# A change to a kernel

A Trainium2 kernel in raw Bass for eight cores. Each change is traced through the code before it is run; then its result is given, and at the end why.

## The inputs

From the reference program:

~~~python
kernel_name = 'mk_macaron_d1_jaxref_1024_ad44dd'
def setup_inputs(seed: int = 0):
    np.random.seed(seed)
    _w = jnp.asarray
    def _L0_attn_setup():
        import jax, jax.numpy as jnp
        import numpy as np
        EMBED_DIM = 1024
        NUM_HEADS = 16
        D_K = EMBED_DIM // NUM_HEADS
        MAX_LEN = 1024
        BATCH = 4
        SEQ = 1024
        key = jax.random.key(seed)
        ks = jax.random.split(key, 6)
        s = 1.0 / np.sqrt(EMBED_DIM)
        return {'x': jax.random.normal(ks[0], (BATCH, SEQ, EMBED_DIM), jnp.float32), 'Wq': jax.random.normal(ks[1], (EMBED_DIM, EMBED_DIM), jnp.float32) * s, 'bq': jnp.zeros((EMBED_DIM,), jnp.float32), 'Wk': jax.random.normal(ks[2], (EMBED_DIM, EMBED_DIM), jnp.float32) * s, 'bk': jnp.zeros((EMBED_DIM,), jnp.float32), 'Wv': jax.random.normal(ks[3], (EMBED_DIM, EMBED_DIM), jnp.float32) * s, 'bv': jnp.zeros((EMBED_DIM,), jnp.float32), 'Wo': jax.random.normal(ks[4], (EMBED_DIM, EMBED_DIM), jnp.float32) * s, 'bo': jnp.zeros((EMBED_DIM,), jnp.float32), 'rel_table': jax.random.normal(ks[5], (2 * MAX_LEN - 1, D_K), jnp.float32)}
    _L0_attn_in = _L0_attn_setup()
    def _L0_ffn_setup():
        import jax, jax.numpy as jnp
        import numpy as np
        DM = 1024
        NEXPERTS = 32
        EXPERTSETS = 4
        EXPERTSIZE = 32
        BATCH, SEQ = (4, 2048)
        key = jax.random.key(seed)
        k0, k1, k2, k3 = jax.random.split(key, 4)
        scale = 0.02
        x = jax.random.normal(k0, (BATCH, SEQ, DM), jnp.float32)
        controller = jax.random.normal(k1, (DM, NEXPERTS, EXPERTSETS), jnp.float32) * scale
        f1 = jax.random.normal(k2, (DM, NEXPERTS, EXPERTSETS, EXPERTSIZE), jnp.float32) * scale
        bias = jnp.zeros((NEXPERTS, EXPERTSETS, EXPERTSIZE), jnp.float32)
        f2 = jax.random.normal(k3, (NEXPERTS, EXPERTSETS, EXPERTSIZE, DM), jnp.float32) * scale
        return {'x': x, 'controller': controller, 'f1': f1, 'bias': bias, 'f2': f2}
    _L0_ffn_in = _L0_ffn_setup()
    _d = {
        "L0_attn_x": _L0_attn_in["x"],
        "L0_attn_Wq": _L0_attn_in["Wq"],
        "L0_attn_bq": _L0_attn_in["bq"],
        "L0_attn_Wk": _L0_attn_in["Wk"],
        "L0_attn_bk": _L0_attn_in["bk"],
        "L0_attn_Wv": _L0_attn_in["Wv"],
        "L0_attn_bv": _L0_attn_in["bv"],
        "L0_attn_Wo": _L0_attn_in["Wo"],
        "L0_attn_bo": _L0_attn_in["bo"],
        "L0_attn_rel_table": _L0_attn_in["rel_table"],
        "L0_ffn_controller": _L0_ffn_in["controller"],
        "L0_ffn_f1": _L0_ffn_in["f1"],
        "L0_ffn_bias": _L0_ffn_in["bias"],
        "L0_ffn_f2": _L0_ffn_in["f2"],
    }
    _x0 = _d["L0_attn_x"]
    _d["L0_attn_x"] = jax.random.normal(jax.random.fold_in(jax.random.key(seed), 1), (8, 2048, 1024), dtype=_x0.dtype)
    del _x0
    return _d
~~~

## The kernel

This version passes the check below. Parts that the changes do not touch are left out, as marked.

~~~python
import numpy as np
from contextlib import ExitStack
import concourse.bass as bass
import concourse.mybir as mybir
from concourse.bass_utils import run_bass_kernel_spmd
from concourse.ap import AP
F32 = mybir.dt.float32
AF = mybir.ActivationFunctionType
ALU = mybir.AluOpType
AX = mybir.AxisListType
S = 2048
DM = 1024
NPAIR = 8
NT = 16
NES = 128
TG = 32
FF = 32
# ... lines 18 to 44 stand in the diff
XNT = 2304
WB = XNT + 8192
QB = WB + 6144
GB = QB + 12288
SB0 = GB + 4096
XB = SB0 + 8192
YB = XB + 4096
OB = YB + 8192
BVA = OB + 1024
# ... lines 54 to 62 left out
LNB = RZB + 4
assert LNB + 4 * 16 <= SCRW
XLB = SB0
XNB = XB
NU = 16 * NPAIR
# ... lines 68 to 74 left out
def tbase(m):
    return NPAIR_TC * (m // 16) + sum(len(tchunks(k)) for k in range(m % 16))
# ... lines 77 to 87 left out
def rbase(n, hf):
    k = (n // 16) * sum(nred(q) for q in range(16)) + sum(nred(q) for q in range(n % 16))
    return k + (2 * len(segs(n % 16, 0)) if hf else 0)
def build_nc():
# ... lines 92 to 96 left out
    wot = nc.dram_tensor("wot", [DM, DM], F32, kind="ExternalInput").ap()
# ... lines 98 to 100 left out
    borep = nc.dram_tensor("borep", [128, DM], F32, kind="ExternalInput").ap()
    gttd = nc.dram_tensor("gttd", [128, 4095], F32, kind="ExternalInput").ap()
    ctrlc = nc.dram_tensor("ctrlc", [128, 1024], F32, kind="ExternalInput").ap()
    f1r = nc.dram_tensor("f1r", [DM, NES * FF], F32, kind="ExternalInput").ap()
# ... lines 105 to 110 left out
    xs1 = nc.dram_tensor("xs1", [S, DM], F32).ap()
    xs2 = nc.dram_tensor("xs2", [S, DM], F32).ap()
    aofm = nc.dram_tensor("aofm", [DM, S], F32).ap()
# ... lines 114 to 116 left out
    with ExitStack() as stack:
        SCR = stack.enter_context(nc.sbuf_tensor("SCR", [128, SCRW], F32))
        IDENT = stack.enter_context(nc.sbuf_tensor("IDENT", [128, 128], F32))
        TIE4 = stack.enter_context(nc.sbuf_tensor("TIE4", [128, 128], F32))
# ... lines 121 to 123 left out
        PS = stack.enter_context(nc.psum_tensor("PS", [128, 4096], F32))
        SB = SCR[:, :].tensor
        PSB = PS[:, :].tensor
        MKB = MASK[:, :].tensor
        def scr(lo, hi, p0=0, p1=128):
            return SCR[p0:p1, lo:hi]
        def sem(name):
            return stack.enter_context(nc.semaphore(name))
        def sems(name, n):
            return [sem(name + str(k)) for k in range(n)]
        ld, gm, cl = sem("ld"), sem("gm"), sem("cl")
        hx = sems("hx", 4)
        s_hbn, s_hmv, s_hln, s_hrd, s_h = sem("s_hbn"), sem("s_hmv"), sem("s_hln"), sem("s_hrd"), sem("s_h")
        s_hT, s_he, s_lg, s_ta, s_mx, s_pm, s_pT, s_pb = (
            sem("s_hT"), sem("s_he"), sem("s_lg"), sem("s_ta"), sem("s_mx"), sem("s_pm"), sem("s_pT"), sem("s_pb"))
        f1l, s_dp, s_da, s_dd, s_f1 = sems("f1l", 2), sem("s_dp"), sem("s_da"), sem("s_dd"), sem("s_f1")
# ... lines 140 to 148 stand in the diff
        s_xt, s_xe, xw, wl, xl = sem("s_xt"), sem("s_xe"), sems("xw", 4), sems("wl", 2), sems("xl", 2)
        s_nb, s_pq, s_qe, s_vp, s_ve = sem("s_nb"), sem("s_pq"), sem("s_qe"), sem("s_vp"), sem("s_ve")
        s_tb, s_te, gs, ps = sem("s_tb"), sem("s_te"), sems("gs", 4), sems("ps", 2)
        s_ct, s_mn, s_xp, s_tr = sem("s_ct"), sem("s_mn"), sem("s_xp"), sem("s_tr")
        ex, s_dg, s_pv, s_rc, s_rr = sems("ex", 2), sem("s_dg"), sem("s_pv"), sem("s_rc"), sem("s_rr")
        s_rz, s_oc, s_om, ow = sem("s_rz"), sem("s_oc"), sem("s_om"), sems("ow", 2)
# ... lines 155 to 175 stand in the diff
            for j in range(32):
                for b, done in ((0, s_ia), (1, s_id)):
# ... lines 178 to 184 stand in the diff
            for k in range(8):
                e.wait_ge(iw[k], 16 * 8 * (l + 1))
            for t in range(4):
                sp_inter(e, l, t)
            for t in range(NT):
                if t + 4 < NT:
                    e.wait_ge(s_cb, 16 * l + t + 1)
# ... lines 192 to 203 stand in the diff
                e.dma_start(out=AP(SB, WB + 3072 * (p % 2) + 1024 * n, [[SCRW, 128], [128, 8], [1, 128]]),
                            in_=AP(wt.tensor, 128 * p, [[DM, 128], [128 * DM, 8], [1, 128]])).then_inc(wl[p % 2], 16)
        def sp_chunk(e, ci):
            e.dma_start(out=AP(SB, XNT + 4096 * (ci % 2), [[SCRW, 128], [512, 8], [1, 512]]),
                        in_=AP(xnt.tensor, 512 * (ci % 4), [[S, 128], [128 * S, 8], [1, 512]])).then_inc(xl[ci % 2], 16)
        def sp_pos(e, n):
            q = n % 16
            j0, j1 = jwin(q)
            gn = tbase(n + 1)
            for g in range(gn - len(tchunks(q)), gn):
                e.wait_ge(gs[g % 4], 16 * (g // 4 + 1))
            if n >= 2:
                e.wait_ge(s_tr, 2 * (n - 1))
            e.dma_start(out=AP(SB, SB0 + 4096 * (n % 2) + j0, [[SCRW, 128], [2048, 2], [1, j1 - j0]]),
                        in_=AP(gsl.tensor, (n % 3) * 256 * QW + 127,
                               [[QW - 1, 128], [128 * QW, 2], [1, j1 - j0]])).then_inc(ps[n % 2], 16)
        def sp_exchange(e, n):
            e.wait_ge(s_tr, 2 * (n + 1))
            if n >= 2:
                e.wait_ge(s_pv, n - 1)
            for d in (1, 3):
                for a in range(4):
                    c = (a + d) % 4
                    e.dma_start(out=AP(SB, SCRW * 32 * c + YB + 4096 * (n % 2) + 512 * a, [[SCRW, 32], [2048, 2], [1, 512]]),
                                in_=AP(SB, SCRW * 32 * a + XB + 512 * c,
                                       [[SCRW, 32], [2048, 2], [1, 512]])).then_inc(ex[n % 2], 16)
        def sp_attn(e):
            for k in range(4):
                e.wait_ge(so0[k], 64)
            for t in range(NT):
# ... lines 234 to 243 left out
                e.dma_start(out=scr(XLB + 1024 * (t % 4), XLB + 1024 * (t % 4) + 1024),
                            in_=xs1[128 * t:128 * (t + 1), :]).then_inc(lt[t % 4], 16)
            for c in range(4):
                e.wait_ge(s_xe, 4 * (c + 1))
                e.dma_start(out=AP(xnt.tensor, 512 * c, [[S, 128], [128 * S, 8], [1, 512]]),
                            in_=AP(SB, XNT + 4096 * (c % 2), [[SCRW, 128], [512, 8], [1, 512]])).then_inc(xw[c], 16)
            for c in range(4):
                e.wait_ge(xw[c], 16)
# ... lines 252 to 286 stand in the diff
                        in_=scr(OB + 512 * (k % 2), OB + 512 * (k % 2) + 512)).then_inc(ow[k % 2], 16)
        def pool_attn(e):
            for n in range(NU):
                e.wait_ge(s_tr, 2 * (n + 1))
                if n >= 2:
                    e.wait_ge(s_pv, n - 1)
                for d in (0, 2):
                    for a in range(4):
                        c = (a + d) % 4
                        i = e.tensor_copy(AP(SB, SCRW * 32 * c + YB + 4096 * (n % 2) + 512 * a,
                                             [[SCRW, 32], [2048, 2], [1, 512]]),
                                          AP(SB, SCRW * 32 * a + XB + 512 * c, [[SCRW, 32], [2048, 2], [1, 512]]))
# ... lines 299 to 309 stand in the diff
            e.wait_ge(s_he, 16 * l + t + 1)
            if t == 0:
                e.wait_ge(cl, 16 * (l + 1))
# ... lines 313 to 327 stand in the diff
            if m == 0:
                e.wait_ge(s_pb, 16 * l + 2 * k + 2)
            if d >= 2:
                if d % 2 == 0:
                    e.wait_ge(s_da, 32 * l + d // 2)
                else:
                    e.wait_ge(s_dd, 32 * l + d // 2)
            for t in (2 * k, 2 * k + 1):
# ... lines 336 to 343 stand in the diff
            if k == 0:
                e.wait_ge(f1l[m % 2], 16 * (4 * l + m // 2 + 1))
                e.wait_ge(s_da, 32 * l + 4 * (m + 1))
# ... lines 347 to 355 stand in the diff
        def pe_f2(e, l, j):
            if j % 4 == 0:
                e.wait_ge(s_in, 8 * l + j // 4 + 1)
# ... lines 359 to 361 left out
            if j >= 2:
                e.wait_ge(s_ia, 32 * l + j - 1)
                e.wait_ge(s_id, 32 * l + j - 1)
# ... lines 365 to 372 stand in the diff
            e.wait_ge(il[t % 4], 16 * (4 * l + t // 4 + 1))
            if t == 0:
                e.wait_ge(s_ia, 32 * (l + 1))
                e.wait_ge(s_id, 32 * (l + 1))
            if t >= 4:
                e.wait_ge(s_res, 16 * l + t - 3)
# ... lines 379 to 396 stand in the diff
                        pe_dispatch(e, l, m, k)
                    if m >= 1:
                        pe_f1(e, l, m - 1, k)
            for j in range(32):
                pe_f2(e, l, j)
            for t in range(NT):
                pe_combine(e, l, t)
        def pe_content(e, n, hf):
            p, q = n // 16, n % 16
            for b in range(2):
                for h in range(2):
                    i = e.matmul(PS[:, 1024 * h + 512 * b:1024 * h + 512 * b + 512],
# ... lines 409 to 414 left out
        def pe_table(e, m, k):
            p, q = m // 16, m % 16
            o, wd = tchunks(q)[k][1]
            g = tbase(m) + k
# ... lines 419 to 421 left out
            for h in range(2):
                i = e.matmul(PS[:, 2048 + 512 * h:2048 + 512 * h + wd],
# ... lines 424 to 431 left out
        def pe_vblock(e, v):
            p, ci, b = v // 16, v // 4, v % 4
            for m in range(8):
                x0 = XNT + 4096 * (ci % 2) + 512 * m + 128 * b
                w0 = WB + 3072 * (p % 2) + 2048 + 128 * m
                i = e.matmul(PS[:, 3072:3200], scr(x0, x0 + 128), scr(w0, w0 + 128), start=(m == 0), stop=(m == 7))
            i.then_inc(s_vp, 1)
        def pe_qk(e, ci, w, m0, m1, out):
            p = ci // 4
            for m in range(m0, m1):
                w0 = WB + 3072 * (p % 2) + 1024 * w + 128 * m
                x0 = XNT + 4096 * (ci % 2) + 512 * m
# ... lines 444 to 460 left out
        def pe_attn(e):
# ... lines 462 to 487 left out
            for n in range(NU):
# ... lines 489 to 491 left out
                if n >= 1:
                    e.wait_ge(s_mn, rbase(n, 0))
# ... lines 494 to 498 left out
                if n >= 1 and v < 16 * NPAIR:
# ... lines 500 to 503 left out
                    if n >= 2:
                        e.wait_ge(s_om, n - 1)
                    pe_vblock(e, v)
                pe_table_at(e, n, 1)
                e.wait_ge(s_mn, rbase(n, 1))
                pe_content(e, n, 1)
                pe_table_at(e, n, 2)
                if proj:
# ... lines 512 to 517 left out
                    pe_qk(e, ci, s // 2, 4 * (s % 2), 4 * (s % 2) + 4, PS[:, 3584:4096])
                pe_table_at(e, n, 3)
                if n >= 1:
                    if v < 16 * NPAIR:
                        e.wait_ge(s_ve, v + 1)
                    elif n >= 2:
# ... lines 524 to 599 stand in the diff
                k = 2 * (j % 4) + 1
# ... lines 601 to 609 stand in the diff
                                       ALU.mult, ALU.add).then_inc(s_res, 1)
        def dve_scores(e, n, hf):
            q, r = n % 16, rbase(n, hf)
# ... lines 613 to 617 left out
            for k, (a, b, far) in enumerate(sg):
                for h in range(2):
                    st = SB0 + 4096 * (n % 2) + 2048 * h
                    mn = MNB + 4 * h + 8 * (n % 2)
                    acc = scr(mn + off + k, mn + off + k + 1)
                    if off + k:
                        e.wait_ge(s_mn, r + 2 * k + h - 1)
# ... lines 625 to 627 left out
                    pc = PS[:, 1024 * h + a - 1024 * hf:1024 * h + b - 1024 * hf]
                    if far:
                        fc = FCB + 2 * (n % 3) + h
                        e.tensor_scalar(scr(st + a, st + b), pc, scr(fc, fc + 1), init, ALU.add, ALU.min,
                                        accum_out=acc).then_inc(s_mn, 1)
                    else:
                        e.tensor_tensor_reduce(scr(st + a, st + b), pc, scr(st + a, st + b), 1.0, init,
                                               ALU.add, ALU.min, acc).then_inc(s_mn, 1)
        def dve_turn(e, n, h):
# ... lines 637 to 640 left out
            e.transpose(AP(SB, XB + 2048 * h, [[SCRW, 128], [512, 4], [32, 16], [1, 32]]),
                        AP(SB, SB0 + 4096 * (n % 2) + 2048 * h,
                           [[SCRW, 128], [32, 4], [128, 16], [1, 32]])).then_inc(s_tr, 1)
        def dve_recip(e, n):
            z = ZB + 2 * (n % 2)
            e.reciprocal(scr(RZB + 2 * (n % 2), RZB + 2 * (n % 2) + 2), scr(z, z + 2)).then_inc(s_rc, 1)
            e.wait_ge(s_rc, n + 1)
# ... lines 648 to 656 stand in the diff
        def dve_v(e, v):
            p = v // 16
            v0 = QB + 6144 * (p % 2) + 4096 + 128 * (v % 16)
            e.wait_ge(s_vp, v + 1)
            e.tensor_tensor(scr(v0, v0 + 128), PS[:, 3072:3200], scr(BVA + 128 * p, BVA + 128 * p + 128),
                            ALU.add).then_inc(s_ve, 1)
        def dve_norm(e, t):
            x0 = XLB + 1024 * (t % 4)
            st = LNB + 16 * (t % 4)
            e.wait_ge(lt[t % 4], 16 * (t // 4 + 1))
            for k in range(2):
                e.bn_stats(scr(st + 6 * k, st + 6 * k + 6), scr(x0 + 512 * k, x0 + 512 * k + 512)).then_inc(s_bn, 1)
            e.wait_ge(s_bn, 2 * t + 2)
            e.bn_aggr(scr(st + 12, st + 14), scr(st, st + 12)).then_inc(s_mv, 1)
        def dve_xn(e, t):
            x0 = XLB + 1024 * (t % 4)
            st = LNB + 16 * (t % 4)
            xb = XNB + 1024 * (t % 4)
# ... lines 675 to 677 left out
            e.tensor_scalar(scr(xb, xb + 1024), scr(x0, x0 + 1024), scr(st + 12, st + 13), scr(st + 15, st + 16),
                            ALU.subtract, ALU.mult).then_inc(s_xn, 1)
        def dve_attn(e):
            dve_norm(e, 0)
            for t in range(NT + 4):
                if t + 1 < NT:
                    dve_norm(e, t + 1)
                if t < NT:
# ... lines 686 to 692 left out
            for n in range(NU):
                dve_scores(e, n, 0)
                if n >= 1 and n + 15 < 16 * NPAIR:
                    dve_v(e, n + 15)
                dve_scores(e, n, 1)
                dve_turn(e, n, 0)
                dve_turn(e, n, 1)
# ... lines 700 to 760 stand in the diff
            g = tbase(m) + k
            o, wd = tchunks(q)[k][1]
            e.wait_ge(s_tb, g + 1)
            if (q < 7 and k == len(tchunks(q)) - 1) or (q > 8 and k == 0):
                c = wd - 1 if q < 7 else 0
                e.activation(scr(FCB + 2 * (m % 3), FCB + 2 * (m % 3) + 2),
                             AP(PSB, 2048 + c, [[4096, 128], [512, 2]]), AF.Copy, scale=1.0)
            if g >= 4:
                e.wait_ge(gs[g % 4], 16 * (g // 4))
            gb = GB + 1024 * (g % 4)
            e.activation(AP(SB, gb, [[SCRW, 128], [512, 2], [1, wd]]),
                         AP(PSB, 2048, [[4096, 128], [512, 2], [1, wd]]),
                         AF.Copy, scale=1.0).then_inc(s_te, 1)
        def act_store(e, m, k):
            q = m % 16
            g = tbase(m) + k
            o, wd = tchunks(q)[k][1]
            e.wait_ge(s_te, g + 1)
            e.dma_start(out=AP(gsl.tensor, (m % 3) * 256 * QW + o, [[QW, 128], [128 * QW, 2], [1, wd]]),
                        in_=AP(SB, GB + 1024 * (g % 4), [[SCRW, 128], [512, 2], [1, wd]])).then_inc(gs[g % 4], 16)
        def act_table_at(e, n, pos, store):
            if n + 2 < NU:
# ... lines 783 to 788 left out
        def act_exp(e, n, h):
            st = SB0 + 4096 * (n % 2) + 2048 * h
# ... lines 791 to 796 left out
        def act_qk(e, ci, w, src):
# ... lines 798 to 802 left out
            if w == 0:
                e.activation(scr(dst, dst + 512), src, AF.Identity, bias=scr(NBQ + p, NBQ + p + 1),
                             scale=-0.125).then_inc(s_qe, 1)
            else:
                e.activation(scr(dst, dst + 512), src, AF.Identity, bias=scr(BKA + p, BKA + p + 1),
                             scale=1.0).then_inc(s_qe, 1)
# ... lines 809 to 812 left out
        def act_rstd(e, t):
            st = LNB + 16 * (t % 4)
            e.wait_ge(s_mv, t + 1)
            e.activation(scr(st + 14, st + 15), scr(st + 13, st + 14), AF.Ln, bias=EPS[:, 0:1],
                         scale=1.0).then_inc(s_ln, 1)
            e.wait_ge(s_ln, t + 1)
            e.activation(scr(st + 15, st + 16), scr(st + 14, st + 15), AF.Exp, scale=-0.5).then_inc(s_rd, 1)
        def act_attn(e):
            for t in range(4):
                act_rstd(e, t)
            for t in range(NT):
                c, b = t // 4, t % 4
                e.wait_ge(s_xt, t + 1)
                if b == 0 and c >= 2:
                    e.wait_ge(s_vp, 4 * (c - 1))
                    e.wait_ge(xw[c - 2], 16)
                e.activation(AP(SB, XNT + 4096 * (c % 2) + 128 * b, [[SCRW, 128], [512, 8], [1, 128]]),
                             PS[:, 1024 * (t % 2):1024 * (t % 2) + 1024], AF.Copy, scale=1.0).then_inc(s_xe, 1)
                if b == 3:
# ... lines 832 to 834 left out
                    act_qk(e, c, 0, PS[:, 3584:4096])
                    act_qk(e, c, 1, PS[:, 2048:2560])
# ... lines 837 to 840 left out
            for n in range(NU):
# ... lines 842 to 851 left out
                if p + 1 < NPAIR and s % 2 == 1:
                    act_qk(e, ci, s // 2, PS[:, 3584:4096])
                act_table_at(e, n, 3, False)
                if n >= 1:
                    act_ocopy(e, n - 1)
# ... lines 857 to 868 stand in the diff
                e.dma_start(out=IDENT[:, :], in_=identh[:, :]).then_inc(ld, 16)
                e.dma_start(out=TIE4[:, :], in_=tie4h[:, :]).then_inc(ld, 16)
                e.dma_start(out=MASK[:, :], in_=maskh[:, :]).then_inc(ld, 16)
                e.dma_start(out=F1B[:, :], in_=f1bt[:, :]).then_inc(ld, 16)
                sp_ffn(e, 0, x, xs1, so0)
                sp_attn(e)
                sp_ffn(e, 1, xs2, out, so1)
                for k in range(4):
                    e.wait_ge(so1[k], 64)
# ... lines 878 to 894 left out
            def _(e):
                e.wait_ge(ld, 64)
                e.wait_ge(gm, 1)
                act_ffn(e, 0, x, so0)
# ... lines 899 to 937 left out
~~~

## The check

Each version is built for the chip and then run in the instruction-level simulator with its race detector on. The run must end, and the outputs must be finite and agree with the reference within bounds. A version can fail by a data race, a semaphore race, a deadlock, NaN or inf, wrong values, a read of memory that it has not written, or a refusal by the build. The simulator fills memory that was never written with NaN and refuses most reads of bytes that still belong to an earlier tile. The race detector takes semaphore waits and drains, with what follows from them, as order. Queue order serves between TensorE's matmuls and transposes, except in the row-tile case below; on another engine it does not order a compute instruction's write after an earlier compute instruction's read, whatever the distance. It also counts as data races, when nothing orders them, two engines on one PSUM bank and 32-partition quadrant, reads included; two matmuls from different row tiles of one tiling mode into one bank and quadrant; and two Pool instructions in which different Q7 cores both read or both write the same 16 partitions, the cores being counted from each operand's start partition. A wait on an engine's compute instruction covers its earlier compute instructions. Most reads of SBUF or PSUM bytes last written under another tensor's name are refused, padding included.

## Change 1, to the kernel above

~~~diff
--- before.py
+++ after.py
@@ -18,27 +18,28 @@
 NG = 64
 QW = 2175
 SCRW = 56256
-HB = 0
-DT = 16384
-FW = 32768
-PB = 40960
-PTB = 45056
-CT = 47104
-HLN = 48128
-MXB = 48192
-XR = DT
-HTB = DT + 4096
-LGB = DT + 6144
+HB = (0, 37120)
+DT = (16384, 0)
+FW = ((32768, 36864), (33024, 28928))
+PB = (40960, 22784)
+PTB = (45056, 26880)
+CT = (47104, 54528)
+HLN = (48128, 55552)
+MXB = (48192, 55616)
+XR = (16384, 28928)
+HTB = (20480, 0)
+LGB = (22528, 2048)
 F2W = HB
-INB = HB + 12288
+INB = (HB[0] + 12288, HB[1] + 12288)
 ITS = DT
 XC = PB
-INTER = (DT + 8192, DT + 12288, FW, FW + 4096)
-assert MXB + 16 <= SCRW
-AOF = 0
-WOB = 16384
-XTO = 24576
-BOR = 26624
+INTER = tuple((DT[k] + 8192, DT[k] + 12288, FW[k][0], FW[k][1]) for k in range(2))
+HTP = ((0, 1024), (2048, 2048))
+LGP = ((2048, 2560), (3072, 3456))
+PTP = ((3072, 3584), (3584, 3712))
+WOB = 2304
+AOF = tuple(10496 + 2048 * p for p in range(5)) + (33024, 35072, 20736)
+BOR = 53504
 RT = 0
 RT0 = 896
 RTW = 2303
@@ -140,9 +141,9 @@
         s_fe, s_in, f2l, s_f2, s_ia, s_id = sem("s_fe"), sem("s_in"), sems("f2l", 12), sem("s_f2"), sem("s_ia"), sem("s_id")
         iw, il, cx = sems("iw", 8), sems("il", 4), sems("cx", 4)
         s_cb, s_res = sem("s_cb"), sem("s_res")
-        so0, so1, sa = sems("so0", 4), sems("so1", 4), sems("sa", 2)
+        so0, so1, sa = sems("so0", 4), sems("so1", 4), sems("sa", 4)
         gt, rt, wo = sem("gt"), sem("rt"), sem("wo")
-        oa, xt = sem("oa"), sems("xt", 2)
+        oa, xt = sem("oa"), sems("xt", 4)
         s_op, s_o1, s_o2 = sem("s_op"), sem("s_o1"), sem("s_o2")
         lt, s_bn, s_mv, s_ln, s_rd, s_xn = (
             sems("lt", 4), sem("s_bn"), sem("s_mv"), sem("s_ln"), sem("s_rd"), sem("s_xn"))
@@ -155,21 +156,34 @@
         def f2_count(l, j):
             return l * len(range(j % 12, 32, 12)) + j // 12 + 1
         def sp_ffn(e, l, src, dst, so):
-            if l == 1:
-                for k in range(2):
-                    e.wait_ge(sa[k], 16 * 8)
-            for t in range(NT):
-                if t == 2:
-                    e.dma_start(out=scr(CT, CT + 1024), in_=ctrlc[:, :]).then_inc(cl, 16)
-                if t >= 4:
-                    e.wait_ge(s_h, 16 * l + t - 3)
-                e.dma_start(out=scr(XR + 1024 * (t % 4), XR + 1024 * (t % 4) + 1024),
-                            in_=src[128 * t:128 * (t + 1), :]).then_inc(hx[t % 4], 16)
-            for m in range(8):
+            if l == 0:
+                for t in range(NT):
+                    if t == 2:
+                        e.dma_start(out=scr(CT[l], CT[l] + 1024), in_=ctrlc[:, :]).then_inc(cl, 16)
+                    if t >= 4:
+                        e.wait_ge(s_h, t - 3)
+                    e.dma_start(out=scr(XR[l] + 1024 * (t % 4), XR[l] + 1024 * (t % 4) + 1024),
+                                in_=src[128 * t:128 * (t + 1), :]).then_inc(hx[t % 4], 16)
+                sp_f1(e, l, 0)
+            else:
+                for t in range(NT):
+                    if t >= 1 and t + 3 < NT:
+                        e.wait_ge(s_h, 16 * l + t)
+                        e.wait_ge(sa[(t - 1) % 4], 16 * ((t - 1) // 4 + 1))
+                        sp_residual(e, t + 3)
+                    if t == NT - 1:
+                        e.wait_ge(s_op, NT)
+                        sp_f1(e, l, 0)
+                    e.wait_ge(s_o2, t + 1)
+                    e.dma_start(out=xs2[128 * t:128 * (t + 1), :],
+                                in_=scr(XR[l] + 1024 * (t % 4), XR[l] + 1024 * (t % 4) + 1024)).then_inc(sa[t % 4], 16)
+                e.wait_ge(s_h, 16 * (l + 1))
+                for k in range(4):
+                    e.wait_ge(sa[k], 64)
+            for m in range(1, 8):
                 if m >= 2:
                     e.wait_ge(s_f1, 64 * l + 8 * (m - 1))
-                e.dma_start(out=scr(FW + 4096 * (m % 2), FW + 4096 * (m % 2) + 4096),
-                            in_=f1r[128 * m:128 * (m + 1), :]).then_inc(f1l[m % 2], 16)
+                sp_f1(e, l, m)
             e.wait_ge(s_dp, 64 * (l + 1))
             for j in range(12):
                 sp_f2(e, l, j)
@@ -178,7 +192,7 @@
                     e.wait_ge(done, 32 * l + j + 1)
                     k = 2 * (j % 4) + b
                     e.dma_start(out=itb[256 * j + 128 * b:256 * j + 128 * b + 128, :],
-                                in_=scr(ITS + 1024 * k, ITS + 1024 * k + 1024)).then_inc(iw[k], 16)
+                                in_=scr(ITS[l] + 1024 * k, ITS[l] + 1024 * k + 1024)).then_inc(iw[k], 16)
                 if j + 12 < 32:
                     e.wait_ge(s_f2, 32 * l + j + 1)
                     sp_f2(e, l, j + 12)
@@ -192,12 +206,18 @@
                     sp_inter(e, l, t + 4)
                 e.wait_ge(s_res, 16 * l + t + 1)
                 e.dma_start(out=dst[128 * t:128 * (t + 1), :],
-                            in_=scr(XC + 1024 * (t % 4), XC + 1024 * (t % 4) + 1024)).then_inc(so[t % 4], 16)
+                            in_=scr(XC[l] + 1024 * (t % 4), XC[l] + 1024 * (t % 4) + 1024)).then_inc(so[t % 4], 16)
+        def sp_f1(e, l, m):
+            e.dma_start(out=scr(FW[l][m % 2], FW[l][m % 2] + 4096),
+                        in_=f1r[128 * m:128 * (m + 1), :]).then_inc(f1l[m % 2], 16)
+        def sp_residual(e, t):
+            e.dma_start(out=scr(XR[1] + 1024 * (t % 4), XR[1] + 1024 * (t % 4) + 1024),
+                        in_=xs1[128 * t:128 * (t + 1), :]).then_inc(xt[t % 4], 16)
         def sp_f2(e, l, j):
-            e.dma_start(out=scr(F2W + 1024 * (j % 12), F2W + 1024 * (j % 12) + 1024),
+            e.dma_start(out=scr(F2W[l] + 1024 * (j % 12), F2W[l] + 1024 * (j % 12) + 1024),
                         in_=f2r[128 * j:128 * (j + 1), :]).then_inc(f2l[j % 12], 16)
         def sp_inter(e, l, t):
-            e.dma_start(out=scr(INTER[t % 4], INTER[t % 4] + 4096),
+            e.dma_start(out=scr(INTER[l][t % 4], INTER[l][t % 4] + 4096),
                         in_=AP(itb.tensor, 4 * t * DM, [[NG * DM, 128], [1, 4096]])).then_inc(il[t % 4], 16)
         def sp_weights(e, p):
             for n, wt in enumerate((wqt, wkt, wvt)):
@@ -252,35 +272,44 @@
             e.wait_ge(s_vp, 12)
             sp_chunk(e, 4)
             sp_pos(e, 0)
-            for n in range(NU):
+            for n in range(NU - 1):
                 if n % 16 == 1 and n // 16 + 2 < NPAIR:
                     sp_weights(e, n // 16 + 2)
                 ci = n // 4 + 5
                 if n % 4 == 1 and ci < 4 * NPAIR:
                     e.wait_ge(s_vp, 4 * (ci - 1))
                     sp_chunk(e, ci)
-                if n + 1 < NU:
-                    sp_pos(e, n + 1)
-                if n % 4 == 1 and n >= 5:
+                sp_pos(e, n + 1)
+                if n % 4 == 1 and 5 <= n < 117:
                     sp_ostore(e, n // 4 - 1)
                 sp_exchange(e, n)
-            sp_ostore(e, NU // 4 - 1)
-            e.wait_ge(ow[0], 16 * NU // 8)
-            e.wait_ge(ow[1], 16 * NU // 8)
-            e.dma_start(out=scr(BOR, BOR + 1024), in_=borep[:, :]).then_inc(wo, 16)
-            for m in range(8):
-                e.dma_start(out=scr(WOB + 1024 * m, WOB + 1024 * (m + 1)),
-                            in_=wot[128 * m:128 * (m + 1), :]).then_inc(wo, 16)
-            for t in range(NT + 1):
-                if t < NT:
-                    if t >= 2:
-                        e.wait_ge(sa[t % 2], 16 * (t // 2))
-                    e.dma_start(out=scr(XTO + 1024 * (t % 2), XTO + 1024 * (t % 2) + 1024),
-                                in_=xs1[128 * t:128 * (t + 1), :]).then_inc(xt[t % 2], 16)
-                if t >= 1:
-                    e.wait_ge(s_o2, t)
-                    e.dma_start(out=xs2[128 * (t - 1):128 * t, :],
-                                in_=scr(XTO + 1024 * ((t - 1) % 2), XTO + 1024 * ((t - 1) % 2) + 1024)).then_inc(sa[(t - 1) % 2], 16)
+                if 113 <= n < 126:
+                    sp_outproj(e, n - 113)
+            for p in (5, 6):
+                sp_aof(e, p)
+            for k in range(4):
+                e.wait_ge(gs[k], 16 * len(range(k, tbase(NU), 4)))
+            for t in range(4):
+                sp_residual(e, t)
+            sp_exchange(e, NU - 1)
+        def sp_aof(e, p):
+            e.dma_start(out=scr(AOF[p], AOF[p] + 2048), in_=aofm[128 * p:128 * (p + 1), :]).then_inc(oa, 16)
+        def sp_outproj(e, k):
+            if k == 0:
+                e.wait_ge(s_vp, 16 * NPAIR)
+                e.wait_ge(s_pv, 16 * (NPAIR - 1))
+            if k < 8:
+                e.dma_start(out=scr(WOB + 1024 * k, WOB + 1024 * (k + 1)),
+                            in_=wot[128 * k:128 * (k + 1), :]).then_inc(wo, 16)
+            else:
+                sp_aof(e, k - 8)
+            if k == 4:
+                e.wait_ge(s_ve, 16 * NPAIR)
+                e.dma_start(out=scr(CT[1], CT[1] + 1024), in_=ctrlc[:, :]).then_inc(cl, 16)
+            if k == 5:
+                e.wait_ge(ow[0], 16 * 14)
+                e.wait_ge(ow[1], 16 * 14)
+                e.dma_start(out=scr(BOR, BOR + 1024), in_=borep[:, :]).then_inc(wo, 16)
         def sp_ostore(e, k):
             e.wait_ge(s_om, 4 * (k + 1))
             e.dma_start(out=aofm[128 * (k // 4):128 * (k // 4) + 128, 512 * (k % 4):512 * (k % 4) + 512],
@@ -299,11 +328,12 @@
                 i.then_inc(s_dg, 1)
         def pe_hT(e, l, t):
             e.wait_ge(s_h, 16 * l + t + 1)
-            if t >= 2:
-                e.wait_ge(s_he, 16 * l + t - 1)
+            if t >= 2 - l:
+                e.wait_ge(s_he, 16 * l + t - 1 + l)
             for m in range(8):
-                i = e.matmul(PS[:, 1024 * (t % 2) + 128 * m:1024 * (t % 2) + 128 * m + 128],
-                             scr(HB + 1024 * t + 128 * m, HB + 1024 * t + 128 * m + 128),
+                o = HTP[l][t % 2] + 128 * m
+                i = e.matmul(PS[:, o:o + 128],
+                             scr(HB[l] + 1024 * t + 128 * m, HB[l] + 1024 * t + 128 * m + 128),
                              IDENT[:, :], start=True, stop=True, is_transpose=True)
             i.then_inc(s_hT, 1)
         def pe_logits(e, l, t):
@@ -313,15 +343,15 @@
             if t >= 2:
                 e.wait_ge(s_ta, 16 * l + t - 1)
             for m in range(8):
-                h0 = HTB + 1024 * (t % 2) + 128 * m
-                i = e.matmul(PS[:, 2048 + 512 * (t % 2):2176 + 512 * (t % 2)],
-                             scr(CT + 128 * m, CT + 128 * (m + 1)), scr(h0, h0 + 128), start=(m == 0), stop=(m == 7))
+                h0 = HTB[l] + 1024 * (t % 2) + 128 * m
+                i = e.matmul(PS[:, LGP[l][t % 2]:LGP[l][t % 2] + 128],
+                             scr(CT[l] + 128 * m, CT[l] + 128 * (m + 1)), scr(h0, h0 + 128), start=(m == 0), stop=(m == 7))
             i.then_inc(s_lg, 1)
         def pe_perm(e, l, t):
             e.wait_ge(s_pm, 16 * l + t + 1)
             if t >= 2:
                 e.wait_ge(s_pb, 16 * l + t - 1)
-            e.matmul(PS[:, 3072 + 512 * (t % 2):3200 + 512 * (t % 2)], scr(PTB + 128 * t, PTB + 128 * (t + 1)),
+            e.matmul(PS[:, PTP[l][t % 2]:PTP[l][t % 2] + 128], scr(PTB[l] + 128 * t, PTB[l] + 128 * (t + 1)),
                      IDENT[:, :], start=True, stop=True, is_transpose=True).then_inc(s_pT, 1)
         def pe_dispatch(e, l, m, k):
             d = 8 * m + k
@@ -336,8 +366,8 @@
                 for b in range(2):
                     o = 1024 * (k % 2) + 512 * b + 256 * (t % 2)
                     i = e.matmul(PS[:, o:o + 256],
-                                 scr(HB + 1024 * t + 128 * m, HB + 1024 * t + 128 * m + 128, 64 * b, 64 * b + 64),
-                                 scr(PB + 256 * t, PB + 256 * t + 256, 64 * b, 64 * b + 64),
+                                 scr(HB[l] + 1024 * t + 128 * m, HB[l] + 1024 * t + 128 * m + 128, 64 * b, 64 * b + 64),
+                                 scr(PB[l] + 256 * t, PB[l] + 256 * t + 256, 64 * b, 64 * b + 64),
                                  start=True, stop=True)
             i.then_inc(s_dp, 1)
         def pe_f1(e, l, m, k):
@@ -347,9 +377,9 @@
                 e.wait_ge(s_dd, 32 * l + 4 * (m + 1))
             for es in range(16 * k, 16 * k + 16):
                 j, a = es // 4, es % 4
-                w0 = FW + 4096 * (m % 2) + 32 * es
+                w0 = FW[l][m % 2] + 32 * es
                 i = e.matmul(PS[32 * a:32 * a + 32, 2048 + 64 * j:2112 + 64 * j], scr(w0, w0 + 32),
-                             scr(DT + 8192 * (m % 2) + 64 * es, DT + 8192 * (m % 2) + 64 * es + 64),
+                             scr(DT[l] + 8192 * (m % 2) + 64 * es, DT[l] + 8192 * (m % 2) + 64 * es + 64),
                              start=(m == 0 and j % 8 == 0), stop=(m == 7), skip_group_check=True,
                              tile_position=(0, 32 * a))
             i.then_inc(s_f1, 1)
@@ -365,8 +395,8 @@
             for nb in range(2):
                 for b in range(2):
                     o = 1024 * ((2 * j + b) % 4) + 512 * nb
-                    w0 = F2W + 1024 * (j % 12) + 512 * nb
-                    i = e.matmul(PS[:, o:o + 512], scr(INB + 128 * j, INB + 128 * j + 128, 64 * b, 64 * b + 64),
+                    w0 = F2W[l] + 1024 * (j % 12) + 512 * nb
+                    i = e.matmul(PS[:, o:o + 512], scr(INB[l] + 128 * j, INB[l] + 128 * j + 128, 64 * b, 64 * b + 64),
                                  scr(w0, w0 + 512, 64 * b, 64 * b + 64), start=True, stop=True)
             i.then_inc(s_f2, 1)
         def pe_combine(e, l, t):
@@ -379,18 +409,29 @@
             for nb in range(2):
                 for a in range(4):
                     o = 1024 * (t % 4) + 512 * nb
-                    r = INTER[t % 4] + 1024 * a + 512 * nb
-                    i = e.matmul(PS[32 * a:32 * a + 32, o:o + 512], scr(PTB + 128 * t + 32 * a, PTB + 128 * t + 32 * a + 32),
+                    r = INTER[l][t % 4] + 1024 * a + 512 * nb
+                    i = e.matmul(PS[32 * a:32 * a + 32, o:o + 512], scr(PTB[l] + 128 * t + 32 * a, PTB[l] + 128 * t + 32 * a + 32),
                                  scr(r, r + 512), start=True, stop=True, tile_position=(0, 32 * a))
             i.then_inc(s_cb, 1)
         def pe_ffn(e, l):
-            for i in range(NT + 3):
-                if i < NT:
-                    pe_hT(e, l, i)
-                if 1 <= i <= NT:
-                    pe_logits(e, l, i - 1)
-                if i >= 3:
-                    pe_perm(e, l, i - 3)
+            if l == 0:
+                for i in range(NT + 3):
+                    if i < NT:
+                        pe_hT(e, l, i)
+                    if 1 <= i <= NT:
+                        pe_logits(e, l, i - 1)
+                    if i >= 3:
+                        pe_perm(e, l, i - 3)
+            else:
+                for i in range(1, NT + 4):
+                    if 2 <= i < NT:
+                        pe_outproj(e, i)
+                    if i <= NT:
+                        pe_hT(e, l, i - 1)
+                    if 2 <= i <= NT + 1:
+                        pe_logits(e, l, i - 2)
+                    if i >= 4:
+                        pe_perm(e, l, i - 4)
             for m in range(9):
                 for k in range(8):
                     if m < 8:
@@ -524,76 +565,93 @@
                         e.wait_ge(s_om, n - 1)
                     pe_values(e, n - 1)
                 pe_table_at(e, n, 4)
+            e.wait_ge(wo, 16 * 9)
+            e.wait_ge(oa, 16 * 7)
+            e.wait_ge(s_mn, rbase(NU, 0))
+            pe_outproj(e, 0)
+            pe_outproj(e, 1)
             e.wait_ge(s_om, NU - 1)
             pe_values(e, NU - 1)
-            e.wait_ge(s_om, NU)
-            e.wait_ge(wo, 16 * 9)
-            e.wait_ge(oa, 128)
-            for t in range(NT):
-                if t >= 1:
-                    e.wait_ge(s_o2, t)
+        def pe_outproj(e, t):
+            e.wait_ge(s_om, 16 * (NPAIR - 1) + t + 1)
+            if t >= 2:
+                e.wait_ge(s_o1, t - 1)
+            for m in range(8):
                 for nb in range(2):
-                    for m in range(8):
-                        mm = e.matmul(PS[:, 2048 + 512 * nb:2560 + 512 * nb],
-                                      scr(AOF + 2048 * m + 128 * t, AOF + 2048 * m + 128 * (t + 1)),
-                                      scr(WOB + 1024 * m + 512 * nb, WOB + 1024 * m + 512 * (nb + 1)),
-                                      start=(m == 0), stop=(m == 7))
-                mm.then_inc(s_op, 1)
+                    o = 1024 * (t % 2) + 512 * nb
+                    i = e.matmul(PS[:, o:o + 512], scr(AOF[m] + 128 * t, AOF[m] + 128 * (t + 1)),
+                                 scr(WOB + 1024 * m + 512 * nb, WOB + 1024 * m + 512 * (nb + 1)),
+                                 start=(m == 0), stop=(m == 7))
+            i.then_inc(s_op, 1)
         def dve_hnorm(e, l, t):
-            x0 = XR + 1024 * (t % 4)
-            st = HLN + 16 * (t % 4)
-            e.wait_ge(hx[t % 4], 16 * (4 * l + t // 4 + 1))
+            x0 = XR[l] + 1024 * (t % 4)
+            st = HLN[l] + 16 * (t % 4)
+            if l == 0:
+                e.wait_ge(hx[t % 4], 16 * (t // 4 + 1))
+            else:
+                e.wait_ge(s_o2, t + 1)
             for k in range(2):
                 e.bn_stats(scr(st + 6 * k, st + 6 * k + 6), scr(x0 + 512 * k, x0 + 512 * k + 512)).then_inc(s_hbn, 1)
             e.wait_ge(s_hbn, 32 * l + 2 * t + 2)
             e.bn_aggr(scr(st + 12, st + 14), scr(st, st + 12)).then_inc(s_hmv, 1)
         def dve_h(e, l, t):
-            x0 = XR + 1024 * (t % 4)
-            st = HLN + 16 * (t % 4)
+            x0 = XR[l] + 1024 * (t % 4)
+            st = HLN[l] + 16 * (t % 4)
             e.wait_ge(s_hrd, 16 * l + t + 1)
-            e.tensor_scalar(scr(HB + 1024 * t, HB + 1024 * (t + 1)), scr(x0, x0 + 1024), scr(st + 12, st + 13),
+            e.tensor_scalar(scr(HB[l] + 1024 * t, HB[l] + 1024 * (t + 1)), scr(x0, x0 + 1024), scr(st + 12, st + 13),
                             scr(st + 15, st + 16), ALU.subtract, ALU.mult).then_inc(s_h, 1)
         def dve_choose(e, l, t):
-            lg, mx = LGB + 128 * (t % 2), MXB + 4 * (t % 2)
+            lg, mx = LGB[l] + 128 * (t % 2), MXB[l] + 4 * (t % 2)
             n = 16 * l + t + 1
             e.wait_ge(s_lg, n)
-            e.tensor_tensor(scr(lg, lg + 128), PS[:, 2048 + 512 * (t % 2):2176 + 512 * (t % 2)], TIE4[:, :],
+            e.tensor_tensor(scr(lg, lg + 128), PS[:, LGP[l][t % 2]:LGP[l][t % 2] + 128], TIE4[:, :],
                             ALU.add).then_inc(s_ta, 1)
             e.wait_ge(s_ta, n)
             e.reduce_max(scr(mx, mx + 4), AP(SB, lg, [[SCRW, 128], [32, 4], [1, 32]]), axis=AX.X).then_inc(s_mx, 1)
             e.wait_ge(s_mx, n)
-            e.tensor_tensor(AP(SB, PTB + 128 * t, [[SCRW, 128], [32, 4], [1, 32]]),
+            e.tensor_tensor(AP(SB, PTB[l] + 128 * t, [[SCRW, 128], [32, 4], [1, 32]]),
                             AP(SB, lg, [[SCRW, 128], [32, 4], [1, 32]]),
                             AP(SB, mx, [[SCRW, 128], [1, 4], [0, 32]]), ALU.is_equal).then_inc(s_pm, 1)
         def dve_perm(e, l, t):
             e.wait_ge(s_pT, 16 * l + t + 1)
-            e.tensor_tensor(AP(SB, PB + 256 * t, [[SCRW, 128], [128, 2], [1, 128]]),
-                            AP(PSB, 3072 + 512 * (t % 2), [[4096, 128], [0, 2], [1, 128]]),
+            e.tensor_tensor(AP(SB, PB[l] + 256 * t, [[SCRW, 128], [128, 2], [1, 128]]),
+                            AP(PSB, PTP[l][t % 2], [[4096, 128], [0, 2], [1, 128]]),
                             AP(MKB, 0, [[2, 128], [1, 2], [0, 128]]), ALU.mult).then_inc(s_pb, 1)
-        def evict_dispatch(m, k, b):
-            return (AP(SB, DT + 8192 * (m % 2) + 8 * k + 2 * b, [[SCRW, 128], [4, 2], [1, 2], [64, 128]]),
+        def evict_dispatch(l, m, k, b):
+            return (AP(SB, DT[l] + 8192 * (m % 2) + 8 * k + 2 * b, [[SCRW, 128], [4, 2], [1, 2], [64, 128]]),
                     AP(PSB, 1024 * (k % 2) + 512 * b, [[4096, 128], [256, 2], [128, 2], [1, 128]]))
         def dve_ffn(e, l):
-            dve_hnorm(e, l, 0)
-            for i in range(NT + 4):
-                if i + 1 < NT:
-                    dve_hnorm(e, l, i + 1)
-                if i < NT:
-                    dve_h(e, l, i)
-                if 2 <= i <= NT + 1:
-                    dve_choose(e, l, i - 2)
-                if i >= 4:
-                    dve_perm(e, l, i - 4)
+            if l == 0:
+                dve_hnorm(e, l, 0)
+                for i in range(NT + 4):
+                    if i + 1 < NT:
+                        dve_hnorm(e, l, i + 1)
+                    if i < NT:
+                        dve_h(e, l, i)
+                    if 2 <= i <= NT + 1:
+                        dve_choose(e, l, i - 2)
+                    if i >= 4:
+                        dve_perm(e, l, i - 4)
+            else:
+                for i in range(2, NT + 5):
+                    if i < NT:
+                        dve_outproj(e, l, i)
+                        dve_hnorm(e, l, i)
+                        dve_h(e, l, i)
+                    if 3 <= i <= NT + 2:
+                        dve_choose(e, l, i - 3)
+                    if i >= 5:
+                        dve_perm(e, l, i - 5)
             for m in range(8):
                 for k in (1, 3, 5, 7):
                     e.wait_ge(s_dp, 64 * l + 8 * m + k + 1)
                     if m >= 2 and k == 1:
                         e.wait_ge(s_f1, 64 * l + 8 * (m - 1))
-                    e.tensor_copy(*evict_dispatch(m, k, 0))
-                    e.tensor_copy(*evict_dispatch(m, k, 1)).then_inc(s_dd, 1)
+                    e.tensor_copy(*evict_dispatch(l, m, k, 0))
+                    e.tensor_copy(*evict_dispatch(l, m, k, 1)).then_inc(s_dd, 1)
             for q in range(8):
                 e.wait_ge(s_fe, 32 * l + 4 * (q + 1))
-                i4 = AP(SB, INB + 512 * q, [[SCRW, 128], [128, 4], [64, 2], [1, 64]])
+                i4 = AP(SB, INB[l] + 512 * q, [[SCRW, 128], [128, 4], [64, 2], [1, 64]])
                 e.tensor_tensor(i4, i4, AP(MKB, 0, [[2, 128], [0, 4], [1, 2], [0, 64]]), ALU.mult).then_inc(s_in, 1)
             for j in range(32):
                 e.wait_ge(s_f2, 32 * l + j + 1)
@@ -601,9 +659,9 @@
                 if j >= 4:
                     e.wait_ge(iw[k], 16 * (8 * l + j // 4))
                 o = 1024 * ((2 * j + 1) % 4)
-                e.tensor_copy(scr(ITS + 1024 * k, ITS + 1024 * k + 1024), PS[:, o:o + 1024]).then_inc(s_id, 1)
+                e.tensor_copy(scr(ITS[l] + 1024 * k, ITS[l] + 1024 * k + 1024), PS[:, o:o + 1024]).then_inc(s_id, 1)
             for t in range(NT):
-                xb = scr(XC + 1024 * (t % 4), XC + 1024 * (t % 4) + 1024)
+                xb = scr(XC[l] + 1024 * (t % 4), XC[l] + 1024 * (t % 4) + 1024)
                 e.wait_ge(s_cb, 16 * l + t + 1)
                 e.wait_ge(cx[t % 4], 16 * (4 * l + t // 4 + 1))
                 e.scalar_tensor_tensor(xb, PS[:, 1024 * (t % 4):1024 * (t % 4) + 1024], 0.5, xb,
@@ -648,9 +706,10 @@
             e.tensor_copy(AP(SB, RZR + 128 * (n % 2), [[SCRW, 128], [64, 2], [1, 64]]),
                           AP(SB, RZB + 2 * (n % 2), [[SCRW, 128], [1, 2], [0, 64]])).then_inc(s_rr, 1)
         def dve_scale(e, n):
-            o = OB + 512 * ((n // 4) % 2) + 128 * (n % 4)
+            last = n >= 16 * (NPAIR - 1)
+            o = AOF[NPAIR - 1] + 128 * (n % 16) if last else OB + 512 * ((n // 4) % 2) + 128 * (n % 4)
             e.wait_ge(s_oc, n + 1)
-            if n % 4 == 0 and n >= 8:
+            if n % 4 == 0 and n >= 8 and not last:
                 e.wait_ge(ow[(n // 4) % 2], 16 * (n // 8))
             e.tensor_tensor(scr(o, o + 128), PS[:, 3328:3456],
                             scr(OCB + 128 * (n % 2), OCB + 128 * (n % 2) + 128), ALU.mult).then_inc(s_om, 1)
@@ -700,61 +759,71 @@
                 dve_recip(e, n)
                 if n >= 1:
                     dve_scale(e, n - 1)
+            for t in range(2):
+                dve_outproj(e, 1, t)
+                dve_hnorm(e, 1, t)
+                dve_h(e, 1, t)
             dve_scale(e, NU - 1)
-            for t in range(NT):
-                xb = scr(XTO + 1024 * (t % 2), XTO + 1024 * (t % 2) + 1024)
-                e.wait_ge(s_op, t + 1)
-                e.wait_ge(xt[t % 2], 16 * (t // 2 + 1))
-                e.tensor_tensor(xb, PS[:, 2048:3072], xb, ALU.add).then_inc(s_o1, 1)
-                e.wait_ge(s_o1, t + 1)
-                e.tensor_tensor(xb, xb, scr(BOR, BOR + 1024), ALU.add).then_inc(s_o2, 1)
+        def dve_outproj(e, l, t):
+            xb = scr(XR[l] + 1024 * (t % 4), XR[l] + 1024 * (t % 4) + 1024)
+            e.wait_ge(s_op, t + 1)
+            e.wait_ge(xt[t % 4], 16 * (t // 4 + 1))
+            e.tensor_tensor(xb, PS[:, 1024 * (t % 2):1024 * (t % 2) + 1024], xb, ALU.add).then_inc(s_o1, 1)
+            e.wait_ge(s_o1, t + 1)
+            e.tensor_tensor(xb, xb, scr(BOR, BOR + 1024), ALU.add).then_inc(s_o2, 1)
         def act_hrstd(e, l, t):
-            st = HLN + 16 * (t % 4)
+            st = HLN[l] + 16 * (t % 4)
             n = 16 * l + t + 1
             e.wait_ge(s_hmv, n)
             e.activation(scr(st + 14, st + 15), scr(st + 13, st + 14), AF.Ln, bias=EPS[:, 0:1],
                          scale=1.0).then_inc(s_hln, 1)
             e.wait_ge(s_hln, n)
             e.activation(scr(st + 15, st + 16), scr(st + 14, st + 15), AF.Exp, scale=-0.5).then_inc(s_hrd, 1)
+        def act_hT(e, l, t):
+            e.wait_ge(s_hT, 16 * l + t + 1)
+            if t >= 2:
+                e.wait_ge(s_lg, 16 * l + t - 1)
+            e.activation(scr(HTB[l] + 1024 * (t % 2), HTB[l] + 1024 * (t % 2) + 1024),
+                         PS[:, HTP[l][t % 2]:HTP[l][t % 2] + 1024], AF.Copy, scale=1.0).then_inc(s_he, 1)
         def act_ffn(e, l, src, so):
-            act_hrstd(e, l, 0)
+            if l == 0:
+                act_hrstd(e, l, 0)
             for t in range(NT):
-                if t + 1 < NT:
-                    act_hrstd(e, l, t + 1)
-                e.wait_ge(s_hT, 16 * l + t + 1)
-                if t >= 2:
-                    e.wait_ge(s_lg, 16 * l + t - 1)
-                e.activation(scr(HTB + 1024 * (t % 2), HTB + 1024 * (t % 2) + 1024),
-                             PS[:, 1024 * (t % 2):1024 * (t % 2) + 1024], AF.Copy, scale=1.0).then_inc(s_he, 1)
+                if t + 1 + l < NT:
+                    act_hrstd(e, l, t + 1 + l)
+                act_hT(e, l, t)
             for m in range(8):
                 for k in (0, 2, 4, 6):
                     e.wait_ge(s_dp, 64 * l + 8 * m + k + 1)
                     if m >= 2 and k == 0:
                         e.wait_ge(s_f1, 64 * l + 8 * (m - 1))
-                    o, i = evict_dispatch(m, k, 0)
+                    o, i = evict_dispatch(l, m, k, 0)
                     e.activation(o, i, AF.Copy, scale=1.0)
-                    o, i = evict_dispatch(m, k, 1)
+                    o, i = evict_dispatch(l, m, k, 1)
                     e.activation(o, i, AF.Copy, scale=1.0).then_inc(s_da, 1)
             e.wait_ge(s_f1, 64 * (l + 1))
             for j in range(32):
-                e.activation(AP(SB, INB + 128 * j, [[SCRW, 128], [64, 2], [1, 64]]),
+                e.activation(AP(SB, INB[l] + 128 * j, [[SCRW, 128], [64, 2], [1, 64]]),
                              AP(PSB, 2048 + 64 * j, [[4096, 128], [0, 2], [1, 64]]),
                              AF.Relu, bias=F1B[:, j:j + 1], scale=1.0).then_inc(s_fe, 1)
+            if l == 1:
+                for k in range(4):
+                    e.wait_ge(sa[k], 64)
             for t in range(4):
-                act_residual(e, src, t)
+                act_residual(e, l, src, t)
             for j in range(32):
                 e.wait_ge(s_f2, 32 * l + j + 1)
                 k = 2 * (j % 4)
                 if j >= 4:
                     e.wait_ge(iw[k], 16 * (8 * l + j // 4))
                 o = 1024 * ((2 * j) % 4)
-                e.activation(scr(ITS + 1024 * k, ITS + 1024 * k + 1024), PS[:, o:o + 1024],
+                e.activation(scr(ITS[l] + 1024 * k, ITS[l] + 1024 * k + 1024), PS[:, o:o + 1024],
                              AF.Copy, scale=1.0).then_inc(s_ia, 1)
             for t in range(4, NT):
                 e.wait_ge(so[t % 4], 16 * (t // 4))
-                act_residual(e, src, t)
-        def act_residual(e, src, t):
-            e.dma_start(out=scr(XC + 1024 * (t % 4), XC + 1024 * (t % 4) + 1024),
+                act_residual(e, l, src, t)
+        def act_residual(e, l, src, t):
+            e.dma_start(out=scr(XC[l] + 1024 * (t % 4), XC[l] + 1024 * (t % 4) + 1024),
                         in_=src[128 * t:128 * (t + 1), :]).then_inc(cx[t % 4], 16)
         def act_table(e, m, k):
             q = m % 16
@@ -857,12 +926,9 @@
                 act_table_at(e, n, 3, True)
                 act_table_at(e, n, 4, False)
                 act_table_at(e, n, 4, True)
+            act_hrstd(e, 1, 0)
+            act_hrstd(e, 1, 1)
             act_ocopy(e, NU - 1)
-            e.wait_ge(ow[0], 16 * NU // 8)
-            e.wait_ge(ow[1], 16 * NU // 8)
-            for m in range(8):
-                e.dma_start(out=scr(AOF + 2048 * m, AOF + 2048 * (m + 1)),
-                            in_=aofm[128 * m:128 * (m + 1), :]).then_inc(oa, 16)
         with nc.Block() as block:
             @block.sync
             def _(e):
~~~

### Trace

1. Hunks in diff order.
- Constants: per-layer pairs for HB, DT, FW, PB, PTB, CT, HLN, MXB, XR, HTB, LGB, F2W, INB, ITS, XC, INTER; new PSUM tables HTP, LGP, PTP; AOF in eight pieces, BOR and WOB moved.
- `sa` and `xt` grow to four semaphores.
- `sp_ffn`: layer 1 takes its input from the projection tiles in XR[1], stores xs2 itself, and loads f1 through `sp_f1`.
- sp_attn: Wo, AOF 0..6, BOR and CT[1] loads move into units 113..125; residuals 0..3 and exchange 127 close it.
- PE: `pe_hT`, `pe_logits`, `pe_perm` take addresses by layer; `pe_outproj` is split out, tiles 0 and 1 in attention, 2..15 inside `pe_ffn`.
- DVE: `dve_outproj`, hnorm, h and choose interleaved; `dve_scale` writes pair 7 to AOF[7].
- ACT: `act_hT` split out, `act_hrstd` running two ahead, AOF loads removed.

2. SBUF map at the change-over. XNT 2304..10496, WB 10496..16640, QB 16640..28928, GB 28928..33024, SB0 33024..41216, XB to 45312, YB to 53504, OB to 54528, BVA to 55552. WOB covers XNT; AOF 0..2 cover WB; AOF 3, 4 and 7 cover QB's even-pair half. Can a load overwrite live data? `e.wait_ge(s_vp, 16 * NPAIR)` covers the last V block, hence earlier PE reads of XNT and WB; `e.wait_ge(s_pv, 16 * (NPAIR - 1))` is 112, past pair 6. Both are met by PE unit 112 while SP stands at 113, so nothing waits in a circle.

3. aofm. `sp_ostore` runs at n = 5, 9, .., 113, so k = 0..27, 14 stores on each `ow`. `e.wait_ge(ow[0], 16 * 14)` at k = 5 (n = 118) precedes `sp_aof(0)` at n = 121. Pair 7 never goes through DRAM: `last` begins at n = 112 and writes 20736 + 128*(n%16). `wo` collects 8 + 1 = 9 increments of 16 and `oa` 5 + 2 = 7; the PE waits ask for 9 and 7. BOR over OB is loaded after all 28 stores.

4. AOF 5 and 6 lie on 33024..37120, SB0's even half, last used by unit 126. SP has passed `e.wait_ge(s_tr, 2 * (n + 1))` = 254 in exchange 126, so the transposes have read it. XR[1] is GB: the four `gs` waits count every table store. CT[1] on BVA waits for `s_ve` 128. These hold.

5. Change-over deadlock? PE needs `s_mn` at `rbase(NU, 0)`, then issues projections 0 and 1, then values 127. DVE has finished scale 126 before `dve_outproj(e, 1, 0)`. ACT issues rstd 0 and 1, then ocopy 127. Exchange 127 needs only `s_tr` 256 and `s_pv` 126. No cycle appears. HLN[1] at 55552 lies among small buffers whose addresses are in left-out lines; that overlap cannot be decided here.

6. Projection PSUM. `pe_outproj(t)` writes banks 0, 1 for even t and 2, 3 for odd t, and waits `s_o1, t - 1`, so tile t-2 has been read. HTP[1] is 2048 for both parities, banks 4 and 5. Is a single buffer safe? For layer 1, `if t >= 2 - l` starts at t = 1 with `s_he` 16 + t, the copy-out of tile t-1. That closes the hT banks.

7. Logits PSUM. LGP[1] = (3072, 3456). A bank is 512 fp32 columns; bank 6 is 3072..3583, so 3072..3199 and 3456..3583 are in one bank. LGP[0] was 2048 and 2560, banks 4 and 5. The writer, `e.matmul(PS[:, LGP[l][t % 2]:LGP[l][t % 2] + 128]`, fills 128 partitions; the reader is DVE's `e.tensor_tensor(scr(lg, lg + 128), PS[:, LGP[l][t % 2]:...`. Is matmul t ordered after the read of t-1?

8. Try t = 1. PE at i = 3 runs outproj 3, hT 2, logits 1. logits 1 waits `s_he` 18; its `s_ta` wait is skipped, since `t >= 2` is false. DVE reads logits 0 in `dve_choose(e, 1, 0)` at its i = 3, after outproj 3, hnorm 3 and h 3.
What does PE know of DVE by then? outproj 3 waits `s_o1` 2; hT 2 waits `s_h` 19, which is dve_h of tile 2, in DVE's i = 2. `s_he` 18 comes from act_hT(1), after `act_hrstd(e, l, t + 1 + l)` for tile 3, which waits for `s_hmv` 20: DVE's hnorm 3, in i = 3. That still comes before choose 0. Thus no chain ends at the read of choose 0. In the other direction choose 0 waits only `s_lg` 17, logits 0. The two are unordered.

9. Middle trip, t = 7. logits 7 waits `s_ta` 16 + 6 = 22, the read of tile 5. Through rstd 9 it also follows hnorm 9, in DVE's i = 9; choose 6 comes later in that same trip. Tile 6 is read at 3072 while PE may write tile 7 at 3456. At t = 15, `s_ta` 30 covers tile 13; tile 14's read is still free. The `s_ta` distance of two suits two banks, not two halves of one. The Trainium skill's PSUM page says TensorE writing and VectorE reading one bank × quadrant collide even at disjoint columns, and that guarding goes by bank and quadrant, not by address.

10. Transposed choices: PTP[1] = (3584, 3712), both bank 7. `pe_perm(t)` waits `s_pm` for choose t and `s_pb` 16 + t - 1, the read of t-2. DVE runs choose t at i = t+3 and the read of t-1 at i = t+4. The write of t and the read of t-1 are unordered too.

11. Could bank 6 clash earlier, logits 0 against scale 127 or ocopy 127? act_hT(0) follows rstd 2, which waits for hnorm 2, issued by DVE after scale 127; a wait on a compute instruction covers the engine's earlier compute instructions. ocopy 127 precedes scale 127 through `s_oc`. That one is ordered.

12. The remaining handovers are sound. HB[1] tile 0 on SB0's odd half follows DVE's own transposes through the `s_o1` wait. FW[1][0] over AOF 5 and 6 waits `s_op` 16. FW[1][1] over XR follows `s_h` 32 and the `sa` waits. Residual t+3 waits `s_h` and `sa` of tile t-1, which last held its slot.

13. Weighing: the SBUF moves carry their waits, but logits and permutation tiles in layer 1 were packed two to a bank while the waits kept a distance of two. The logits pair of step 8 is met first, and its missing order does not depend on the schedule. The forecast is a data race in the form of a PSUM bank conflict between TensorE and VectorE in bank 6, with bank 7 following. Columns are disjoint, so the values themselves need not be wrong in the simulator.

Verdict before the run: it fails with a data race (chance of passing: 5 in 100).

### Result

The version failed with a data race.

~~~text
PsumBankConflict: PSUM bank conflict (core 0): PE WRITE(PS) and the earlier DVE READ(PS) both use PSUM bank 6, partitions 0-31, and nothing orders them: the earlier instruction is DVE instruction #2354 and engine PE is only synchronized with DVE instructions through #2352.
Prior Instruction I-22116 : DVE TensorTensor out=[dt.float32@SCR_set+2048:[[56256, 128], [1, 128]]] in=[dt.float32@PS_set+3072:[[4096, 128], [1, 128]], dt.float32@TIE4_set:[[128, 128], [1, 128]]] op=AluOpType.add  update:S[s_ta]++1
Current Instruction I-15851 :  PE Matmult out=[dt.float32@PS_set+3456:[[4096, 128], [1, 128]]] in=[dt.float32@SCR_set+1024:[[56256, 128], [1, 128]], dt.float32@SCR_set+54528:[[56256, 128], [1, 128]]] start_tensor_calc=True stop_tensor_calc=False tile_size=(128, 128) tile_position=(0, 0) 
~~~

## Trying a fix

Step 8 found it: the DVE read of `PS` column 3072 that updates `s_ta` is choose 0, #2354. The PE write at 3456 is logits 1, ordered only through #2352, the `bn_aggr` of tile 3. Step 10 names the same slip in bank 7. Layer 1 needs both waits at distance one.

~~~diff
--- before.py
+++ after.py
@@ -341,6 +341,6 @@
             if t == 0:
                 e.wait_ge(cl, 16 * (l + 1))
-            if t >= 2:
-                e.wait_ge(s_ta, 16 * l + t - 1)
+            if t >= 2 - l:
+                e.wait_ge(s_ta, 16 * l + t - 1 + l)
             for m in range(8):
                 h0 = HTB[l] + 1024 * (t % 2) + 128 * m
@@ -350,6 +350,6 @@
         def pe_perm(e, l, t):
             e.wait_ge(s_pm, 16 * l + t + 1)
-            if t >= 2:
-                e.wait_ge(s_pb, 16 * l + t - 1)
+            if t >= 2 - l:
+                e.wait_ge(s_pb, 16 * l + t - 1 + l)
             e.matmul(PS[:, PTP[l][t % 2]:PTP[l][t % 2] + 128], scr(PTB[l] + 128 * t, PTB[l] + 128 * (t + 1)),
                      IDENT[:, :], start=True, stop=True, is_transpose=True).then_inc(s_pT, 1)
~~~

In layer 1, logits t now waits for `s_ta` 16 + t and permutation t for `s_pb` 16 + t, the reads of tile t-1. Layer 0 is unchanged. The risk is a circle: PE trip i now waits for the choose and permutation of DVE trip i, but these need only projection i, issued earlier in PE trip i, and older PE work. No circle appears. A later overlap, with small buffers or in layer 1's expert phase, could still show. Chance of passing: 85 in 100.

The patched version passed the check.

The run confirms that with both waits moved to the previous tile's read the kernel passes; the patched version was not run on a chip. It cures the fault and keeps the change's packing of two tiles to a bank. It gives up the overlap of a TensorE write with the read of tile t-1. The `s_pb` hunk was not tested alone, so bank 7's need of it rests on the code.

## Why change 1 failed

The deciding rule is in the message and the Trainium skill's PSUM page: two engines collide in one bank and quadrant even at disjoint columns, which raises `PSUM_COLLISION` and mostly corrupts the read. Before the change, consecutive tiles lay in different banks, so a wait on the read of tile t-2 was enough. A chip is open to harm (not run).

The trace in hindsight. The forecast was right, by the true cause: steps 7 and 8 decided it. Step 1 is false where it says "Wo, AOF 0..6, BOR and CT[1] loads move into units 113..125": AOF 0..4 load in units 121..125, and `for p in (5, 6)` stands after the loop, as step 4 assumed. Step 10's second fault, bank 7, is real by the code, though no message reports it; the patched version orders it. Step 5's doubt about HLN[1] rested on left-out lines; the patched version keeps that address and ran clean in the simulator.

To carry over. When PSUM tiles that alternate between two banks are packed into one, in the same quadrants, recount each reuse wait: a wait on the read of tile t-2 does not by itself order the read of tile t-1 against the next TensorE write, and disjoint columns do not make up for that.
